# A change to a kernel

A Trainium2 kernel in raw Bass. Each change is traced through the code before it is run; then its result is given, and at the end why.

## The inputs

The reference program's inputs, by name, type and shape:

~~~text
r_dense_features: float32 [1024, 13]
r_sparse_features: int32 [1024, 7]
L0_rec_tokenizers: int32 [10000]
L0_rec_emb_tables: float32 [7, 10000, 64]
L0_rec_dw1: float32 [13, 64]
L0_rec_db1: float32 [64]
L0_rec_dw2: float32 [64, 32]
L0_rec_db2: float32 [32]
L0_rec_sw1: float32 [7, 64, 64]
L0_rec_sb1: float32 [7, 64]
L0_rec_sw2: float32 [7, 64, 32]
L0_rec_sb2: float32 [7, 32]
L0_rec_pw1: float32 [65536, 512]
L0_rec_pb1: float32 [512]
L0_rec_pw2: float32 [512, 1]
L0_rec_pb2: float32 [1]
~~~

## The kernel

This version passes the check below. Parts that the changes do not touch are left out, as marked.

~~~python
from contextlib import ExitStack
import concourse.bass as bass
from concourse import mybir
ALU = mybir.AluOpType
ACT = mybir.ActivationFunctionType
AX_X = mybir.AxisListType.X
F32 = mybir.dt.float32
F32R = mybir.dt.float32r
I32 = mybir.dt.int32
U32 = mybir.dt.uint32
P = 128
def rec_kernel(nc, dense, sparse, tokens, emb, dw1, db1, dw2, db2, sw1, sb1, sw2, sb2, pw1, pb1, pw2, pb2, out):
    B, D_DENSE = dense.shape
    F, CARD, E = emb.shape
    S_OUT = sw2.shape[2]
    C = (F + 1) * S_OUT
    N_HID = pw1.shape[1]
    BT = B // P
    HALF = 512
    NH = B // HALF
    NT = N_HID // P
    N_PAIRS = (F - 1) // 2
    D_PAD = 32
    K_DENSE = D_DENSE + 1
    assert E == sw1.shape[2] == dw1.shape[1] and 2 * E == P and C == 2 * P and dw2.shape[1] == S_OUT == 32
    assert NT * NH == 8 and BT * P == B and BT == 8 and D_DENSE < D_PAD
    INNER, BLOCK, GROUP, SQUARES, PAIRS = "inner", "block", "group", "squares", "pairs"
    ROUNDS = [(INNER, 0, 0, 1), (BLOCK, 32, 0, 4), (INNER, 0, 1, 1)]
    for z in range(1, C // 64):
        ROUNDS += [(BLOCK, 32, z, 4)] + [(INNER, 0, 2 * z + k, 1) for k in range(2 if z < 3 else 0)]
    for k in range(4):
        ROUNDS += [(GROUP, 64, k, 8)]
    for k in range(4):
        ROUNDS += [(GROUP, 128, k, 16)] + [(INNER, 0, 6 + k, 1)] * (k < 2)
    ROUNDS += [(GROUP, 8, 0, 4), (GROUP, 4, 0, 2), (GROUP, 2, 0, 1), (SQUARES, 0, 0, 1), (PAIRS, 1, 0, 1)]
    STEP_ROUND = [r for r, (_, _, _, n) in enumerate(ROUNDS) for _ in range(n)]
    FIRST = [STEP_ROUND.index(r) for r in range(len(ROUNDS))]
    STEPS = len(STEP_ROUND)
    LAST = STEPS - 1
    SQUARE_STEP = LAST - 1
    assert STEPS == 129 and ROUNDS[STEP_ROUND[SQUARE_STEP]][0] == SQUARES
    TOWER_STEPS = (3, 9, 14)
    SPARE = 6
    PARKED_STEPS = (30, 40)
    HEAD_STEP = 60
    FEATURES_NEEDED = {2: (1,), 3: (2,), 6: (3,), 9: (4,), 10: (0,)}
    W_RING = 4
    CHUNK = 1000
    N_CHUNKS = CARD // CHUNK
    TOK_P = 80
    Q = BT * F
    assert CARD % CHUNK == 0 and CARD % TOK_P == 0
    def buffer_of(r):
        return 0 if r == 0 else (r - 1) % 3
    def tile_at(h, j):
        return 4 * (j % 2) + 2 * h + j // 2
    with ExitStack() as ctx:
        def sb(name, shape, dt=F32):
            return ctx.enter_context(nc.sbuf_tensor(name, shape, dt))
        def sem(name):
            return ctx.enter_context(nc.semaphore(name))
        c_dram = nc.dram_tensor("features_dram", (C, B), F32, kind="Internal")
        psum = ctx.enter_context(nc.psum_tensor("psum", [P, 8, HALF], F32))
        query = sb("query", [P, BT, F], I32)
        query_hi = sb("query_hi", [P, BT, F], I32)
        query_lo = sb("query_lo", [P, BT, F], I32)
        query_hi_f = sb("query_hi_f", [P, Q])
        query_lo_f = sb("query_lo_f", [P, Q])
        valid = sb("valid", [P, BT, F])
        found = sb("found", [P, BT, F])
        table_start = sb("table_start", [P, BT, F], I32)
        row = sb("row", [P, BT, F], U32)
        tok = sb("tok", [TOK_P, CARD // TOK_P], I32)
        tok_want = sb("tok_want", [TOK_P, CARD // TOK_P], I32)
# ... lines 75 to 82 left out
        still = sb("still", [P, 2 * P], F32R)
        dense_raw = sb("dense_raw", [P, BT, D_DENSE])
        dense_in = sb("dense_in", [P, BT, D_PAD])
        dense_t = sb("dense_t", [P, 2, P])
        hidden_d = sb("hidden_d", [P, HALF])
        w1_d = sb("w1_d", [P, E])
        w2_d = sb("w2_d", [P, S_OUT])
        w2_lane_d = sb("w2_lane_d", [P, 4, P])
        bias_d = sb("bias_d", [P, 4])
        bias_lane_first = sb("bias_lane_first", [P, 1])
        first_in = sb("first_in", [P, BT, E])
        first_t = sb("first_t", [P, HALF])
        first_hid = hidden_d
        w1_first = sb("w1_first", [P, P])
        w2_first = sb("w2_first", [P, S_OUT])
        w2_lane_first = sb("w2_lane_first", [P, P])
        bias1_first = sb("bias1_first", [P, 1])
        tower_in = sb("tower_in", [P, BT, 2 * N_PAIRS, E])
        w1 = sb("w1", [P, N_PAIRS, E])
        w2 = sb("w2", [P, NH, N_PAIRS, S_OUT])
        bias1 = sb("bias1", [P, NH, N_PAIRS])
        bias2 = sb("bias2", [P, N_PAIRS])
        tower_in_t = sb("tower_in_t", [P, N_PAIRS, B])
        hidden = sb("hidden", [P, NT, B])
        feat = sb("feat", [2 * S_OUT, N_PAIRS, B])
        tok_hi = hidden[:, 0, 0:CHUNK].bitcast(I32)
        tok_lo = hidden[:, 1, 0:CHUNK].bitcast(I32)
# ... lines 110 to 112 left out
        rank_i = tower_in_t[:, 1, 0:CHUNK].bitcast(I32)
        rows = sb("rows", [P, 3, 2, B])
        prod = sb("prod", [P, 2, 2, B])
        x_head = sb("x_head", [P, 2, 2, B], F32R)
        x_tail = sb("x_tail", [P, 2, 2, B], F32R)
        w_ij = sb("w_ij", [P, W_RING, 2, N_HID])
        w_ji = sb("w_ji", [P, W_RING, 2, N_HID])
        w_head = sb("w_head", [P, 2, 2, N_HID], F32R)
        w_tail = sb("w_tail", [P, 2, 2, N_HID], F32R)
        head_b1 = hidden[:, 3, 0:N_HID]
        head_w2 = hidden[:, 3, N_HID:2 * N_HID]
        head_b2 = sb("head_b2", [P, 1])
        bias_row = sb("bias_row", [P, N_HID])
        parked = sb("parked", [P, N_PAIRS, NH, HALF])
        bias_src = parked[:, 0, 1, 0:S_OUT]
# ... lines 128 to 148 left out
        bias_row_loaded = sem("bias_row_loaded")
# ... lines 150 to 167 left out
        first_settled = sem("first_settled")
        first_gathered = sem("first_gathered")
        gathered = [sem(f"gathered_{p}") for p in range(N_PAIRS)]
        dense_transposed = sem("dense_transposed")
# ... lines 172 to 175 left out
        seed_done = sem("seed_done")
        lane_ready = sem("lane_ready")
        lower0_ready = sem("lower0_ready")
        lower1_ready = sem("lower1_ready")
# ... lines 180 to 197 left out
        feat_stored = [sem(f"feat_stored_{n}") for n in range(2 + N_PAIRS)]
        rows_loaded = [sem(f"rows_loaded_{b}") for b in range(3)]
        lower_spread = sem("lower_spread")
        early_w_loaded = [sem(f"early_w_loaded_{u}") for u in range(2)]
# ... lines 202 to 204 left out
        w_summed = sem("w_summed")
        prod_ready = sem("prod_ready")
        w_head_ready = sem("w_head_ready")
        x_head_ready = sem("x_head_ready")
        w_tail_ready = sem("w_tail_ready")
        x_tail_ready = sem("x_tail_ready")
        steps_done = sem("steps_done")
        bank_done = sem("bank_done")
        bank_closed = sem("bank_closed")
        bank_parked = sem("bank_parked")
        bank_summed = sem("bank_summed")
        bias_parked = sem("bias_parked")
        logits_done = sem("logits_done")
        result_ready = sem("result_ready")
        result_stored = sem("result_stored")
        def w_dmas(s):
            kind = ROUNDS[STEP_ROUND[s]][0]
            return {INNER: 4, SQUARES: 2, PAIRS: 2}.get(kind, 3)
        def w_count(s):
            return 16 * sum(w_dmas(n) for n in range(s % W_RING, s + 1, W_RING) if n > 0)
        def row_dmas(r):
            kind, m, _k, _n = ROUNDS[r]
            if r < 2:
                return 0
            if kind in (SQUARES, PAIRS):
                return 2
            return 2 if kind in (INNER, BLOCK) or m == 128 else 5
        def row_count(r):
            return 16 * sum(row_dmas(n) for n in range(r + 1) if buffer_of(n) == buffer_of(r))
        def has_sum(s):
            return ROUNDS[STEP_ROUND[s]][0] != SQUARES
        def sum_count(s):
            return sum(has_sum(n) for n in range(s + 1))
        def has_spread(s):
            return ROUNDS[STEP_ROUND[s]][0] in (INNER, BLOCK, GROUP)
        def spread_count(s):
            return sum(has_spread(n) for n in range(1, s + 1))
        def lower_at(s):
            r = STEP_ROUND[s]
            kind, m, k, n = ROUNDS[r]
            first = {BLOCK: 0, GROUP: k * 2 * n}.get(kind, 0)
            return first + 2 * (s - FIRST[r])
        def lanes(kind, m, upper, lower):
            if kind == BLOCK:
                return [[upper, 32], [8 * lower, 4]]
            by_group = [2 * m * (upper + lower), P // m]
            return [[upper, m], by_group] if m >= 64 else [by_group, [upper, m]]
        def w_rows(first, pattern, width=1):
            return bass.AP(pw1.tensor, first * N_HID, [[s * N_HID, n] for s, n in pattern] + [[1, width * N_HID]])
        def inner_rows(k, u, to):
            base = k * 32 * (C + 1)
            if to is w_ij:
                return w_rows(base + 8 * u * C + 16, [[1, 16], [C, 8]])
            return w_rows(base + 16 * C + 8 * u, [[C, 16], [1, 8]])
        def load_first_weights(eng, u, to):
            eng.dma_start(to[:, 0, u, :], inner_rows(0, u, to)).then_inc(early_w_loaded[u], 16)
        def load_weights(eng, s):
            kind, m, k, _n = ROUNDS[STEP_ROUND[s]]
            slot = s % W_RING
            loaded = w_loaded[slot]
            if kind == INNER:
                for u in range(2):
                    eng.dma_start(w_ij[:, slot, u, :], inner_rows(k, u, w_ij)).then_inc(loaded, 16)
                    eng.dma_start(w_ji[:, slot, u, :], inner_rows(k, u, w_ji)).then_inc(loaded, 16)
                return
            if kind == SQUARES:
                for u in range(2):
                    eng.dma_start(w_ij[:, slot, u, :], w_rows(u * P * (C + 1), [[C + 1, P]])).then_inc(loaded, 16)
                return
            t, tiles = lower_at(s), 1 if kind == PAIRS else 2
            origin = k * 64 * (C + 1) if kind == BLOCK else 0
            shape = GROUP if kind == PAIRS else kind
            for u in range(tiles):
                eng.dma_start(w_ij[:, slot, u, :], w_rows(origin + (t + u) * C + m, lanes(shape, m, 1, C))
                              ).then_inc(loaded, 16)
            eng.dma_start(w_ji[:, slot, 0:tiles, :].rearrange("p u n -> p (u n)"),
                          w_rows(origin + m * C + t, lanes(shape, m, C, 1), tiles)).then_inc(loaded, 16)
        def feat_rows(first, pattern):
            return bass.AP(c_dram, first * B, [[s * B, n] for s, n in pattern] + [[1, B]])
        def load_rows(eng, r):
            kind, m, k, _n = ROUNDS[r]
            b = buffer_of(r)
            if kind == INNER:
                eng.dma_start(rows[:, b, 0, :], feat_rows(32 * k + 16, [[1, 16], [0, 8]])).then_inc(rows_loaded[b], 16)
                eng.dma_start(rows[:, b, 1, :], feat_rows(32 * k, [[0, 4], [1, 32]])).then_inc(rows_loaded[b], 16)
            elif kind == SQUARES:
                for u in range(2):
                    eng.dma_start(rows[:, b, u, :], feat_rows(P * u, [[1, P]])).then_inc(rows_loaded[b], 16)
            elif kind == PAIRS:
                for u in range(2):
                    eng.dma_start(rows[:, b, u, :], feat_rows(1 - u, [[2, P]])).then_inc(rows_loaded[b], 16)
            else:
                first = k * 64 if kind == BLOCK else 0
                eng.dma_start(rows[:, b, 0, :], feat_rows(first + m, lanes(kind, m, 1, 0))).then_inc(rows_loaded[b], 16)
                if kind == BLOCK or m == 128:
                    eng.dma_start(rows[:, b, 1, :], feat_rows(first if kind == BLOCK else k * 32, [[0, 4], [1, 32]])
                                  ).then_inc(rows_loaded[b], 16)
                    return
                for q in range(4):
                    if m == 64:
                        lower = feat_rows(k * 16, [[1, 16], [128, 2]])
                    else:
                        lower = feat_rows(64 * q, [[2 * m, 32 // m], [1, m]])
                    eng.dma_start(rows[32 * q:32 * q + 32, b, 1, :], lower).then_inc(rows_loaded[b], 16)
        def spread_mask(s, u):
            kind, m, _k, _n = ROUNDS[STEP_ROUND[s]]
            t = 2 * (s - FIRST[STEP_ROUND[s]]) + u
            if kind == INNER:
                return [8 * u + lane % 8 for lane in range(32)]
            if kind == BLOCK:
                return [8 * (lane % 4) + t for lane in range(32)]
            if m == 128:
                return [t] * 32
            if m == 64:
                return [2 * t + lane % 2 for lane in range(32)]
            return [lane // m * m + t for lane in range(32)]
        END_ORDER = [6, 7, 4, 5, 0, 1, 2, 3]
        QUARTERS = [(0, 0), (0, 1), (1, 0), (1, 1)]
        def cols(h):
            return slice(h * HALF, (h + 1) * HALF)
        def tower_bank(h):
            return SPARE + h
        block = ctx.enter_context(nc.Block())
        @block.sync
        def _(sp):
            sp.dma_start(dense_raw[:], dense.rearrange("(p t) d -> p t d", t=BT)).then_inc(dense_loaded, 16)
            sp.dma_start(w1_d[0:D_DENSE, :], dw1).then_inc(w1_d_loaded, 16)
            sp.dma_start(w2_d[:], bass.AP(dw2.tensor, 0, [[0, NH], [S_OUT, E], [1, S_OUT]])).then_inc(w2_d_loaded, 16)
            load_first_weights(sp, 0, w_ij)
            sp.dma_start(tok[:], tokens.rearrange("(p n) -> p n", p=TOK_P)).then_inc(tok_loaded, 16)
            load_first_weights(sp, 1, w_ij)
            sp.dma_start(bias_row[0:P:32, :], bass.AP(pb1.tensor, 0, [[0, P // 32], [1, N_HID]])
                         ).then_inc(bias_row_loaded, 16)
            sp.wait_ge(first_zeroed, 1)
            for h in range(NH):
                at = slice(E * h, E * h + E)
                sp.dma_start(w1_first[at, at], sw1[0]).then_inc(first_loaded, 16)
                sp.dma_start(w2_first[at, :], sw2[0]).then_inc(first_loaded, 16)
            load_weights(sp, 1)
            with nc.allow_non_contiguous_dma(reason="a few hundred values"):
                for h in range(NH):
                    sp.dma_start(bias1_first[E * h:E * h + E, :], sb1[0:1].rearrange("f h -> h f")
                                 ).then_inc(first_loaded, 16)
                sp.dma_start(bias_lane_first[:], bass.AP(sb2.tensor, 0, [[1, S_OUT], [0, P // S_OUT], [1, 1]])
                             ).then_inc(first_loaded, 16)
            for s in range(2, W_RING):
                load_weights(sp, s)
            for side in range(2):
                at = slice(E * side, E * side + E)
                sp.dma_start(w1[at, :, :], sw1[1 + side:F:2].rearrange("f e h -> e f h")).then_inc(pairs_loaded, 16)
                for h in range(NH):
                    sp.dma_start(w2[at, h, :, :], sw2[1 + (side + h) % 2:F:2].rearrange("f h o -> h f o")
                                 ).then_inc(pairs_loaded, 16)
            with nc.allow_non_contiguous_dma(reason="a few hundred values"):
                for side in range(2):
                    at = slice(E * side, E * side + E)
                    for h in range(NH):
                        sp.dma_start(bias1[at, h, :], sb1[1 + (side + h) % 2:F:2].rearrange("f h -> h f")
                                     ).then_inc(pairs_loaded, 16)
                    sp.dma_start(bias2[at, :], bass.AP(sb2.tensor, S_OUT, [[1, 2 * S_OUT], [2 * S_OUT, N_PAIRS]])
                                 ).then_inc(pairs_loaded, 16)
            for s in range(W_RING, STEPS):
                sp.wait_ge(w_tail_ready, s + 1 - W_RING)
                load_weights(sp, s)
                if s == HEAD_STEP:
                    for to, values in ((head_b1, pb1), (head_w2, pw2)):
                        sp.dma_start(to, bass.AP(values.tensor, 0, [[0, P], [1, N_HID]])).then_inc(head_loaded, 16)
                    sp.dma_start(head_b2[:], bass.AP(pb2.tensor, 0, [[0, P], [1, 1]])).then_inc(head_loaded, 16)
                late = FIRST[3] + 1
                r = {late - 1: None, late: 3}.get(s, STEP_ROUND[s] if s == FIRST[STEP_ROUND[s]] else None)
                if r is None:
                    continue
                for n in FEATURES_NEEDED.get(r, ()):
                    sp.wait_ge(feat_stored[n], 16)
                if r >= 4:
                    sp.wait_ge(prod_ready, FIRST[r - 2])
                load_rows(sp, r)
                if r in (3, 6, 9):
                    sp.wait_ge(rows_loaded[buffer_of(r)], row_count(r))
            sp.wait_ge(result_ready, 1)
            sp.dma_start(out.rearrange("(p t) -> p t", t=BT), result[:]).then_inc(result_stored, 16)
            sp.wait_ge(result_stored, 16)
        @block.gpsimd
        def _(pool):
            nc.gpsimd.memset(ident[:], 0.0).then_inc(ident_ready, 1)
            pool.wait_ge(ident_ready, 1)
            nc.gpsimd.affine_select(out=ident[:], in_=ident[:], compare_op=ALU.not_equal, fill=1.0, base=0,
                                    pattern=[[-1, P]], channel_multiplier=1).then_inc(ident_ready, 1)
            nc.gpsimd.iota(table_start[:], [[0, BT], [CARD, F]], base=0, channel_multiplier=0
                           ).then_inc(pool_consts, 1)
            nc.gpsimd.iota(tok_want[:], [[1, CARD // TOK_P]], base=0, channel_multiplier=CARD // TOK_P
                           ).then_inc(pool_consts, 1)
            pool.wait_ge(pool_consts, 2)
            pool.wait_ge(w1_d_loaded, 16)
            pool.wait_ge(bias1_d_loaded, 16)
            for q in range(1, 4):
                if q > 1:
                    pool.wait_ge(w1_d_copied, q - 1)
                nc.gpsimd.tensor_copy(w1_d[32 * q:32 * q + D_DENSE, :], w1_d[0:D_DENSE, :]).then_inc(w1_d_copied, 1)
            emb_rows = emb.rearrange("f c e -> (f c) e")
            def gather_first(done):
                for j in range(BT // NH):
                    for h in range(NH):
                        t = tile_at(h, j)
                        pool.indirect_dma_start(
                            out=first_in[:, 2 * j + h, :], out_offset=None, in_=emb_rows,
                            in_offset=bass.IndirectOffsetOnAxis(ap=row[:, t, 0:1], axis=0),
                        ).then_inc(done, 16)
            pool.wait_ge(rows_ready, 1)
            gather_first(first_gathered)
            pool.wait_ge(bad_ready, 1)
            bad = pool.value_load(bad_count[0:1, 0:1], min_val=0, max_val=CARD)
            with pool.If(bad > 0):
                nc.gpsimd.iota(rank_i, [[-1, CHUNK]], base=CARD, channel_multiplier=0).then_inc(rank_ready, 1)
                pool.wait_ge(rank_ready, 1)
                with pool.Fori(0, N_CHUNKS) as ch:
                    chunk = bass.AP(tokens.tensor, ch * CHUNK, [[0, P], [1, CHUNK]])
                    pool.dma_start(tok_all, chunk).then_inc(chunk_loaded, 16)
                    pool.wait_ge(chunk_used, ch + 1)
                pool.wait_ge(rows_fixed, 1)
                gather_first(first_again)
                pool.wait_ge(first_again, BT * 16)
            pool.sem_inc(first_settled, 1)
            for f in range(1, F):
                for t in range(BT):
                    pool.indirect_dma_start(
                        out=tower_in[:, t, f - 1, :], out_offset=None, in_=emb_rows,
                        in_offset=bass.IndirectOffsetOnAxis(ap=row[:, t, f:f + 1], axis=0),
                    ).then_inc(gathered[(f - 1) // 2], 16)
        @block.scalar
        def _(act):
            act.dma_start(query[:], sparse.rearrange("(p t) f -> p t f", t=BT)).then_inc(query_loaded, 16)
            act.dma_start(w1_d[D_DENSE:P:D_PAD, :], bass.AP(db1.tensor, 0, [[0, P // D_PAD], [1, E]])
                          ).then_inc(bias1_d_loaded, 16)
            act.wait_ge(ones_ready, 1)
            nc.scalar.activation(sigmoid_warm[:], ones[0:1, :], ACT.Sigmoid)
            act.dma_start(bias_src[0:P:32, :], bass.AP(db2.tensor, 0, [[0, P // 32], [1, S_OUT]])
                          ).then_inc(bias_src_loaded, 16)
            for u in range(2):
# ... lines 444 to 446 left out
            def split_weights(s):
                if s >= 2:
                    act.wait_ge(steps_done, s - 1)
                if has_sum(s):
                    act.wait_ge(w_summed, sum_count(s))
                else:
                    act.wait_ge(w_loaded[s % W_RING], w_count(s))
                tiles = 1 if s == LAST else 2
                nc.scalar.copy(w_head[:, s % 2, 0:tiles, :], w_ij[:, s % W_RING, 0:tiles, :]).then_inc(w_head_ready, 1)
            def split_products(s):
                act.wait_ge(prod_ready, s + 1)
                tiles = 1 if s == LAST else 2
                nc.scalar.copy(x_head[:, s % 2, 0:tiles, :], prod[:, s % 2, 0:tiles, :]).then_inc(x_head_ready, 1)
            def lower_lanes(u, h, bank):
                act.wait_ge(seed_done, 2 * NH * u + h + 1)
                nc.scalar.activation(prod[:, 0, u, cols(h)], psum[:, bank, :], ACT.Identity, bias=bias_d[:, u:u + 1]
                                     ).then_inc(lower1_ready if u else lower0_ready, 1)
            def lower_rows(h):
                act.wait_ge(seed_done, 3 * NH + h + 1)
                nc.scalar.activation(rows[:, 0, 1, cols(h)], psum[:, 4 + h, :], ACT.Identity, bias=bias_d[:, 3:4]
                                     ).then_inc(lane_ready, 1)
            def early_heads(n):
                u, h = QUARTERS[n]
                if n < 3:
                    act.wait_ge(early_prod, n + 1)
                else:
                    act.wait_ge(prod_ready, 1)
                ins = nc.scalar.copy(x_head[:, 0, u, cols(h)], prod[:, 0, u, cols(h)])
                if n < 3:
                    ins.then_inc(early_head, 1)
                else:
                    ins.then_inc(x_head_ready, 1)
# ... lines 479 to 491 left out
            lower_rows(1)
            act.wait_ge(lane_ready, NH)
            act.dma_start(feat_rows(0, [[1, S_OUT]]), rows[0:S_OUT, 0, 1, :]).then_inc(feat_stored[0], 16)
            act.wait_ge(first_loaded, 7 * 16)
            nc.scalar.copy(w2_lane_first[:].rearrange("p (r q) -> p r q", r=S_OUT),
                           w2_first[:].unsqueeze(2).to_broadcast([P, S_OUT, P // S_OUT])).then_inc(w2_first_ready, 1)
            act.wait_ge(first_done, 1)
            nc.scalar.copy(first_t[:], psum[:, 6, :]).then_inc(first_t_ready, 1)
# ... lines 500 to 502 left out
            for h in range(NH):
                act.wait_ge(first_done, 3 + h)
                nc.scalar.activation(rows[:, 0, 0, cols(h)], psum[:, 6 + h, :], ACT.Identity,
                                     bias=bias_lane_first[:]).then_inc(first_lane_ready, 1)
            split_weights(1)
            act.wait_ge(first_prod, 1)
            nc.scalar.copy(x_head[:, 1, :, cols(0)], prod[:, 1, :, cols(0)]).then_inc(first_head, 1)
            act.wait_ge(prod_ready, 2)
            nc.scalar.copy(x_head[:, 1, :, cols(1)], prod[:, 1, :, cols(1)]).then_inc(x_head_ready, 1)
            act.wait_ge(first_lane_ready, NH)
            act.dma_start(feat_rows(S_OUT, [[1, S_OUT]]), rows[0:P:4, 0, 0, :]).then_inc(feat_stored[1], 16)
            def tower_inputs(p):
                for h in range(NH):
                    act.wait_ge(transposed, NH * p + h + 1)
                    nc.scalar.copy(tower_in_t[:, p, cols(h)], psum[:, tower_bank(h), :]).then_inc(in_t_ready, 1)
            def tower_hidden(p):
                act.wait_ge(pairs_loaded, 12 * 16)
                for h in range(NH):
                    act.wait_ge(layer1_done, 4 * p + 2 * h + 2)
                    nc.scalar.activation(hidden[:, p, cols(h)], psum[:, tower_bank(h), :], ACT.Relu,
                                         bias=bias1[:, h, p:p + 1]).then_inc(hidden_ready, 1)
            def tower_features(p):
                for h in range(NH):
                    act.wait_ge(layer2_done, 4 * p + 2 * h + 2)
                    at = slice(2 * S_OUT * h, 2 * S_OUT * h + 2 * S_OUT)
                    nc.scalar.activation(feat[:, p, cols(h)], psum[at, tower_bank(h), :], ACT.Identity,
                                         bias=bias2[at, p:p + 1]).then_inc(feat_ready, 1)
                act.wait_ge(feat_ready, NH * (p + 1))
                act.dma_start(feat_rows(64 * (p + 1), [[1, 64]]), feat[:, p, :]).then_inc(feat_stored[2 + p], 16)
            for s in range(2, STEPS):
                p = TOWER_STEPS.index(s - 1) if s - 1 in TOWER_STEPS else None
                if p is not None:
                    for n in range(NH):
                        act.wait_ge(bank_closed, NH * p + n + 1)
                        nc.scalar.copy(parked[:, p, n, :], psum[:, SPARE + n, :]).then_inc(bank_parked, 1)
                split_weights(s)
                if p is not None:
                    tower_inputs(p)
                split_products(s)
                if p is not None:
                    tower_hidden(p)
                    tower_features(p)
            act.wait_ge(head_loaded, 48)
            act.wait_ge(logits_done, BT)
            nc.scalar.activation(result[:], logits[:], ACT.Sigmoid, bias=head_b2[:]).then_inc(result_ready, 1)
        @block.vector
        def _(dve):
            chain = [0]
            def link(ins):
                chain[0] += 1
                ins.then_inc(dve_step, 1)
                dve.wait_ge(dve_step, chain[0])
            v = nc.vector
            def upper_product(n):
                u, h = QUARTERS[n]
                dve.wait_ge(seed_done, NH + h + 1)
                if u:
                    dve.wait_ge(lower1_ready, h + 1)
                else:
                    dve.wait_ge(lower0_dve if h else lower0_ready, 1)
                v.scalar_tensor_tensor(out=prod[:, 0, u, cols(h)], in0=psum[:, 6 + h, :], scalar=bias_d[:, 2:3],
                                       in1=prod[:, 0, u, cols(h)], op0=ALU.add, op1=ALU.mult
                                       ).then_inc(early_prod if n < 3 else prod_ready, 1)
            def early_sum(u):
                dve.wait_ge(early_w_loaded[u], 2 * 16)
                v.tensor_tensor(w_ij[:, 0, u, :], w_ij[:, 0, u, :], w_ji[:, 0, u, :], ALU.add
                                ).then_inc(w_summed if u else early_w_sum, 1)
# ... lines 570 to 577 left out
            dve.wait_ge(query_loaded, 16)
            link(v.tensor_scalar(valid[:], query[:], 0.0, None, ALU.is_ge))
            link(v.scalar_tensor_tensor(out=valid[:], in0=query[:], scalar=float(CARD - 1), in1=valid[:],
                                        op0=ALU.is_le, op1=ALU.mult))
# ... lines 582 to 593 left out
            v.tensor_copy(bias_line[64:65].rearrange("p (a r) -> p a r", r=8),
                          bias_src[64:65, 16:32].unsqueeze(2).to_broadcast([1, 16, 8])).then_inc(bias_src_ready, 1)
            v.tensor_copy(bias_line[96:97].rearrange("p (a r) -> p a r", r=S_OUT),
                          bias_src[96:97].unsqueeze(1).to_broadcast([1, P // S_OUT, S_OUT])).then_inc(bias_src_ready, 1)
            dve.wait_ge(w2_d_loaded, 16)
            v.tensor_copy(w2_lane_d[:, 0, :].rearrange("p (q r) -> p q r", r=8),
# ... lines 600 to 602 left out
            dve.wait_ge(dense_layer1, 4)
            v.tensor_scalar(hidden_d[:, 2 * P:HALF], psum[:, 3, 0:2 * P], 0.0, None, ALU.max
                            ).then_inc(hidden_d_ready, 1)
            dve.wait_ge(bias_d_done, 1)
            v.tensor_copy(bias_d[:], psum[:, 4, 0:4]).then_inc(bias_d_ready, 1)
            v.tensor_copy(w2_lane_d[:, 1, :].rearrange("p (q r) -> p q r", r=8),
                          w2_d[:, 8:16].unsqueeze(1).to_broadcast([P, P // 8, 8])).then_inc(w2_lane_ready, 1)
            v.tensor_copy(w2_lane_d[:, 3, :].rearrange("p (q r) -> p q r", r=S_OUT),
                          w2_d[:].unsqueeze(1).to_broadcast([P, P // S_OUT, S_OUT])).then_inc(w2_lane_ready, 1)
            def sum_weights(s):
                tiles = 1 if s == LAST else 2
                slot = s % W_RING
                flat = "p u n -> p (u n)"
                dve.wait_ge(w_loaded[slot], w_count(s))
                v.tensor_tensor(w_ij[:, slot, 0:tiles].rearrange(flat), w_ij[:, slot, 0:tiles].rearrange(flat),
                                w_ji[:, slot, 0:tiles].rearrange(flat), ALU.add).then_inc(w_summed, 1)
            def weight_tails(s):
                tiles = 1 if s == LAST else 2
                dve.wait_ge(w_head_ready, s + 1)
                v.tensor_tensor(w_tail[:, s % 2, 0:tiles, :], w_ij[:, s % W_RING, 0:tiles, :],
                                w_head[:, s % 2, 0:tiles, :].bitcast(F32), ALU.subtract).then_inc(w_tail_ready, 1)
            def product_tails(s):
                tiles = 1 if s == LAST else 2
                dve.wait_ge(x_head_ready, s + 1)
                v.tensor_tensor(x_tail[:, s % 2, 0:tiles, :], prod[:, s % 2, 0:tiles, :],
                                x_head[:, s % 2, 0:tiles, :].bitcast(F32), ALU.subtract).then_inc(x_tail_ready, 1)
            def spread_lower(s):
                r = STEP_ROUND[s]
                b = buffer_of(r)
                if s >= 2:
                    dve.wait_ge(x_tail_ready, s - 1)
                if r >= 2:
                    dve.wait_ge(rows_loaded[b], row_count(r))
                if not has_spread(s):
                    return
                for u in range(2):
                    ins = v.stream_shuffle(prod[:, s % 2, u, :], rows[:, b, 1, :], spread_mask(s, u))
                ins.then_inc(lower_spread, 1)
            def multiply(s):
                kind = ROUNDS[STEP_ROUND[s]][0]
                b = buffer_of(STEP_ROUND[s])
                if kind == SQUARES:
                    ins = v.tensor_tensor(prod[:, s % 2], rows[:, b], rows[:, b], ALU.mult)
                elif kind == PAIRS:
                    ins = v.tensor_tensor(prod[:, s % 2, 0, :], rows[:, b, 0, :], rows[:, b, 1, :], ALU.mult)
                else:
                    dve.wait_ge(lower_spread, spread_count(s))
                    ins = v.tensor_tensor(prod[:, s % 2], prod[:, s % 2],
                                          rows[:, b, 0:1, :].to_broadcast([P, 2, B]), ALU.mult)
                ins.then_inc(prod_ready, 1)
            def early_tails(n):
                u, h = QUARTERS[n]
                if n < 3:
                    dve.wait_ge(early_head, n + 1)
                else:
                    dve.wait_ge(x_head_ready, 1)
                ins = v.tensor_tensor(x_tail[:, 0, u, cols(h)], prod[:, 0, u, cols(h)],
                                      x_head[:, 0, u, cols(h)].bitcast(F32), ALU.subtract)
                if n < 3:
                    ins.then_inc(early_tail, 1)
                else:
                    ins.then_inc(x_tail_ready, 1)
            def add_parked(p):
                for n in range(NH):
                    dve.wait_ge(bank_parked, NH * p + n + 1)
                    link(v.tensor_tensor(parked[:, 0, n, :], parked[:, 0, n, :], parked[:, p, n, :], ALU.add))
# ... lines 669 to 693 left out
            sum_weights(1)
            dve.wait_ge(lane_ready, NH)
            spread_lower(1)
            dve.wait_ge(bad_ready, 1)
            bad = dve.value_load(bad_count[0:1, 0:1], min_val=0, max_val=CARD)
            with dve.If(bad > 0):
                gen = [0]
                def glink(ins):
                    gen[0] += 1
                    ins.then_inc(gen_step, 1)
                    dve.wait_ge(gen_step, gen[0])
# ... lines 705 to 712 left out
                with dve.Fori(0, N_CHUNKS) as ch:
# ... lines 714 to 730 left out
                    dve.wait_ge(gen_step, ch * per_chunk + (before + per_chunk - 1))
                    v.tensor_scalar(rank, rank, -float(CHUNK), None, ALU.add).then_inc(gen_step, 1)
                    dve.wait_ge(gen_step, ch * per_chunk + (before + per_chunk))
                    dve.sem_inc(chunk_used, 1)
                end = before + per_chunk * N_CHUNKS
                best3 = best[:].rearrange("p (t f) -> p t f", f=F)
                v.tensor_scalar(valid[:], best3, 0.0, None, ALU.is_gt).then_inc(gen_step, 1)
                v.tensor_scalar(found[:], best3, -1.0, float(CARD), ALU.mult, ALU.add).then_inc(gen_step, 1)
                dve.wait_ge(gen_step, end + 2)
                v.tensor_tensor(found[:], found[:], valid[:], ALU.mult).then_inc(gen_step, 1)
                dve.wait_ge(gen_step, end + 3)
                dve.wait_ge(first_gathered, BT * 16)
                v.tensor_tensor(row[:], found[:], table_start[:], ALU.add).then_inc(rows_fixed, 1)
            dve.wait_ge(lower_spread, 1)
# ... lines 745 to 782 left out
        def _(pe):
            def keep_warm(n, bank):
                for _n in range(n):
                    pe.matmul(psum[:, bank, 0:2 * P], warm[:, 0:P], warm[:], start=True, stop=True)
# ... lines 787 to 809 left out
            def seeds(side, bank_0, bank_1):
                for h, bank in enumerate((bank_0, bank_1)):
                    at = slice(E * h, E * h + E)
                    pe.matmul(psum[:, bank, :], w2_lane_d[at, side, :], hidden_d[at, :], start=True, stop=True
                              ).then_inc(seed_done, 1)
# ... lines 815 to 820 left out
            TERMS = ((w_head, x_head), (w_tail, x_head), (w_head, x_tail))
            def product(bank, term, parity, u, start=False, stop=False):
                w, x = TERMS[term]
                return pe.matmul(psum[:, bank, :], x[:, parity, u, bank * P:(bank + 1) * P], w[:, parity, u, :],
                                 start=start, stop=stop)
            def step_products(step, parity, closing=False):
                pe.wait_ge(w_head_ready, step + 1)
                if isinstance(step, int) and step == 1:
                    pe.wait_ge(first_head, 1)
                    for u in range(2):
                        for bank in range(NT):
                            product(bank, 0, parity, u)
                pe.wait_ge(x_head_ready, step + 1)
                for u in range(2):
                    for bank in range(NT if isinstance(step, int) and step == 1 else 0, 8):
                        product(bank, 0, parity, u)
                pe.wait_ge(w_tail_ready, step + 1)
                for u in range(2):
                    for bank in range(8):
                        product(bank, 1, parity, u)
                pe.wait_ge(x_tail_ready, step + 1)
                if closing:
                    for bank in (6, 7):
                        product(bank, 2, parity, 0)
                        product(bank, 2, parity, 1, stop=True).then_inc(bank_closed, 1)
                for u in range(2):
                    for bank in range(6 if closing else 8):
                        ins = product(bank, 2, parity, u)
                ins.then_inc(steps_done, 1)
            FIRST_HALF, SECOND_HALF = (0, 1, 2, 3), (4, 5)
            def add_zeros(n):
                for _n in range(n):
                    pe.matmul(psum[:, 0, 0:2 * P], still[:, 0:P], still[:], start=False, stop=False)
            pe.wait_ge(bias_row_loaded, 16)
            pe.wait_ge(lower0_ready, 1)
            pe.wait_ge(lower0_dve, 1)
            for bank in FIRST_HALF:
                at = slice(32 * bank, 32 * bank + 1)
                pe.matmul(psum[:, bank, :], warm[at, 0:P].bitcast(F32), bias_row[at, :], start=True, stop=False)
            pe.wait_ge(still_ready, 1)
            add_zeros(4)
            pe.wait_ge(early_w_head, 1)
            pe.wait_ge(early_head, 1)
            for bank in FIRST_HALF:
                product(bank, 0, 0, 0)
            add_zeros(1)
            pe.wait_ge(early_w_tail, 1)
            for bank in FIRST_HALF:
                product(bank, 1, 0, 0)
            pe.wait_ge(lower1_ready, NH)
            pe.wait_ge(w2_lane_ready, 4)
            seeds(3, 4, 5)
            pe.wait_ge(prod_ready, 1)
            pe.wait_ge(tok_checked, 1)
            pe.matmul(psum[0:1, 7, 0:1], tok_bad_any[:], ones[0:TOK_P, :], start=True, stop=True
                      ).then_inc(bad_summed, 1)
            pe.wait_ge(w_head_ready, 1)
            pe.wait_ge(early_head, 3)
            for bank in FIRST_HALF:
                product(bank, 0, 0, 1)
            pe.wait_ge(w_tail_ready, 1)
            for bank in FIRST_HALF:
                product(bank, 1, 0, 1)
            pe.wait_ge(early_tail, 1)
            for bank in FIRST_HALF:
                product(bank, 2, 0, 0)
            pe.wait_ge(prod_ready, 1)
            pe.wait_ge(first_gathered, BT * 16)
            pe.wait_ge(first_settled, 1)
            for j in range(4):
                ins = pe.transpose(psum[:, 6, j * P:(j + 1) * P],
                                   first_in[:, 2 * j:2 * j + 2, :].rearrange("p t e -> p (t e)"), ident[:])
            ins.then_inc(first_done, 1)
            pe.wait_ge(lane_ready, NH)
            for bank in SECOND_HALF:
                for term in range(2):
                    product(bank, term, 0, 0, start=term == 0)
            pe.wait_ge(x_head_ready, 1)
            pe.wait_ge(first_loaded, 7 * 16)
            pe.wait_ge(first_t_ready, 1)
            pe.wait_ge(bad_ready, 1)
            pe.matmul(psum[:, 7, :], w1_first[:], first_t[:], start=True, stop=True).then_inc(first_done, 1)
            for term in range(2):
                for bank in SECOND_HALF:
                    product(bank, term, 0, 1)
            pe.wait_ge(early_tail, 2)
            for bank in SECOND_HALF:
                product(bank, 2, 0, 0)
            pe.wait_ge(w2_first_ready, 1)
            pe.wait_ge(first_hid_ready, 1)
            for h in range(NH):
                at = slice(E * h, E * h + E)
                pe.matmul(psum[:, 6 + h, :], w2_lane_first[at, :], first_hid[at, :], start=True, stop=True
                          ).then_inc(first_done, 1)
            pe.wait_ge(early_tail, 3)
            for bank in FIRST_HALF:
                product(bank, 2, 0, 1)
            pe.wait_ge(x_tail_ready, 1)
            for bank in SECOND_HALF:
                product(bank, 2, 0, 1)
            for bank in (6, 7):
                pe.wait_ge(first_lane_ready, bank - 5)
                for u in range(2):
                    for term in range(3):
                        ins = product(bank, term, 0, u, start=u == 0 and term == 0)
            ins.then_inc(steps_done, 1)
            def transposes(p):
                pe.wait_ge(gathered[p], 2 * BT * 16)
                for h in range(NH):
                    pe.wait_ge(bank_parked, NH * p + h + 1)
                    for j in range(BT // NH):
                        slots = tower_in[:, tile_at(h, j), 2 * p:2 * p + 2, :].rearrange("p s e -> p (s e)")
                        ins = pe.transpose(psum[:, tower_bank(h), j * P:(j + 1) * P], slots, ident[:])
                    ins.then_inc(transposed, 1)
            def layer1(p):
                for h in range(NH):
                    pe.wait_ge(in_t_ready, NH * p + h + 1)
                    for side in range(2):
                        at, to = E * side, E * ((side + h) % 2)
                        pe.matmul(psum[to:to + E, tower_bank(h), :], w1[at:at + E, p, :],
                                  tower_in_t[at:at + E, p, cols(h)], start=True, stop=True).then_inc(layer1_done, 1)
            def layer2(p):
                for h in range(NH):
                    pe.wait_ge(hidden_ready, NH * p + h + 1)
                    for side in range(2):
                        at, to = E * ((side + h) % 2), 2 * S_OUT * h + S_OUT * side
                        pe.matmul(psum[to:to + S_OUT, tower_bank(h), :], w2[at:at + E, h, p, :],
                                  hidden[at:at + E, p, cols(h)], start=True, stop=True).then_inc(layer2_done, 1)
            def tower_step(p, step, parity):
                low = [(term, u, bank) for term in range(3) for u in range(2) for bank in range(SPARE)]
                def others(first, last):
                    for n in range(first, last):
                        if n == 0:
                            pe.wait_ge(w_head_ready, step + 1)
                            pe.wait_ge(x_head_ready, step + 1)
                        elif n == 12:
                            pe.wait_ge(w_tail_ready, step + 1)
                        elif n == 24:
                            pe.wait_ge(x_tail_ready, step + 1)
                        term, u, bank = low[n]
                        product(bank, term, parity, u)
                a, b, c = (24, 29, 33) if p == 0 else (12, 20, 28)
                others(0, a)
                transposes(p)
                others(a, b)
                layer1(p)
                others(b, c)
                layer2(p)
                others(c, 36)
                for h in range(NH):
                    pe.wait_ge(feat_ready, NH * p + h + 1)
                    for term in range(3):
                        for u in range(2):
                            ins = product(SPARE + h, term, parity, u, start=term == 0 and u == 0)
                ins.then_inc(steps_done, 1)
            for step in range(1, 16):
                if step in TOWER_STEPS:
                    pe.wait_ge(pairs_loaded, 12 * 16)
                    tower_step(TOWER_STEPS.index(step), step, step % 2)
                else:
                    step_products(step, step % 2, closing=step + 1 in TOWER_STEPS)
            with pe.Fori(8, SQUARE_STEP // 2) as it:
                for parity in range(2):
                    step_products(it * 2 + parity, parity)
            for step in range(SQUARE_STEP // 2 * 2, SQUARE_STEP):
                step_products(step, step % 2)
            pe.wait_ge(w_tail_ready, SQUARE_STEP + 1)
            pe.wait_ge(x_tail_ready, SQUARE_STEP + 1)
            for bank in END_ORDER:
                for term in range(3):
                    product(bank, term, SQUARE_STEP % 2, 0)
            pe.wait_ge(w_tail_ready, LAST + 1)
            pe.wait_ge(x_tail_ready, LAST + 1)
            LEFT = [(parity, u, term) for parity, u in ((SQUARE_STEP % 2, 1), (LAST % 2, 0)) for term in range(3)]
            for bank in END_ORDER:
                for parity, u, term in LEFT:
                    ins = product(bank, term, parity, u, stop=(parity, u, term) == LEFT[-1])
                ins.then_inc(bank_done, 1)
_INS = ["r_dense_features", "r_sparse_features", "L0_rec_tokenizers", "L0_rec_emb_tables", "L0_rec_dw1",
        "L0_rec_db1", "L0_rec_dw2", "L0_rec_db2", "L0_rec_sw1", "L0_rec_sb1", "L0_rec_sw2", "L0_rec_sb2",
        "L0_rec_pw1", "L0_rec_pb1", "L0_rec_pw2", "L0_rec_pb2"]
def kernel(**inputs):
# ... lines 1003 to 1007 left out
    for name in _INS:
        a = np.ascontiguousarray(inputs[name])
        arrays[f"in_{name}"] = a
        args.append(nc.dram_tensor(f"in_{name}", a.shape, mybir.dt.from_np(a.dtype), kind="ExternalInput").ap())
    out = nc.dram_tensor("out_probability", (arrays["in_r_dense_features"].shape[0],), F32, kind="ExternalOutput").ap()
# ... lines 1013 to 1016 left out
~~~

## The check

Each version is built for the chip and then run in the instruction-level simulator with its race detector on. The run must end, and the outputs must be finite and agree with the reference within bounds. A version can fail by a data race, a semaphore race, a deadlock, NaN or inf, wrong values, a read of memory that it has not written, or a refusal by the build. The simulator fills memory that was never written with NaN and refuses most reads of bytes that still belong to an earlier tile. The race detector takes semaphore waits and drains, with what follows from them, as order. Queue order serves between TensorE's matmuls and transposes, except in the row-tile case below; on another engine it does not order a compute instruction's write after an earlier compute instruction's read, whatever the distance. It also counts as data races, when nothing orders them, two engines on one PSUM bank and 32-partition quadrant, reads included; two matmuls from different row tiles of one tiling mode into one bank and quadrant; and two Pool instructions in which different Q7 cores both read or both write the same 16 partitions, the cores being counted from each operand's start partition. A wait on an engine's compute instruction covers its earlier compute instructions. Most reads of SBUF or PSUM bytes last written under another tensor's name are refused, padding included.

## Change 1, to the kernel above

~~~diff
--- before.py
+++ after.py
@@ -39,11 +39,12 @@
     LAST = STEPS - 1
     SQUARE_STEP = LAST - 1
     assert STEPS == 129 and ROUNDS[STEP_ROUND[SQUARE_STEP]][0] == SQUARES
-    TOWER_STEPS = (3, 9, 14)
+    TOWER_STEPS = (4, 9, 14)
     SPARE = 6
     PARKED_STEPS = (30, 40)
     HEAD_STEP = 60
-    FEATURES_NEEDED = {2: (1,), 3: (2,), 6: (3,), 9: (4,), 10: (0,)}
+    FEATURES_NEEDED = {2: (1,), 4: (2,), 6: (3,), 9: (4,), 10: (0,)}
+    DIRECT_ROUND = 3
     W_RING = 4
     CHUNK = 1000
     N_CHUNKS = CARD // CHUNK
@@ -226,6 +227,8 @@
             kind, m, _k, _n = ROUNDS[r]
             if r < 2:
                 return 0
+            if r == DIRECT_ROUND:
+                return 2 * P // S_OUT
             if kind in (SQUARES, PAIRS):
                 return 2
             return 2 if kind in (INNER, BLOCK) or m == 128 else 5
@@ -331,10 +334,10 @@
             sp.dma_start(w1_d[0:D_DENSE, :], dw1).then_inc(w1_d_loaded, 16)
             sp.dma_start(w2_d[:], bass.AP(dw2.tensor, 0, [[0, NH], [S_OUT, E], [1, S_OUT]])).then_inc(w2_d_loaded, 16)
             load_first_weights(sp, 0, w_ij)
+            sp.dma_start(bias_row[0:P:32, :], bass.AP(pb1.tensor, 0, [[0, P // 32], [1, N_HID]])
+                         ).then_inc(bias_row_loaded, 16)
             sp.dma_start(tok[:], tokens.rearrange("(p n) -> p n", p=TOK_P)).then_inc(tok_loaded, 16)
             load_first_weights(sp, 1, w_ij)
-            sp.dma_start(bias_row[0:P:32, :], bass.AP(pb1.tensor, 0, [[0, P // 32], [1, N_HID]])
-                         ).then_inc(bias_row_loaded, 16)
             sp.wait_ge(first_zeroed, 1)
             for h in range(NH):
                 at = slice(E * h, E * h + E)
@@ -347,6 +350,7 @@
                                  ).then_inc(first_loaded, 16)
                 sp.dma_start(bias_lane_first[:], bass.AP(sb2.tensor, 0, [[1, S_OUT], [0, P // S_OUT], [1, 1]])
                              ).then_inc(first_loaded, 16)
+            sp.wait_ge(first_gathered, BT * 16)
             for s in range(2, W_RING):
                 load_weights(sp, s)
             for side in range(2):
@@ -365,21 +369,22 @@
                                  ).then_inc(pairs_loaded, 16)
             for s in range(W_RING, STEPS):
                 sp.wait_ge(w_tail_ready, s + 1 - W_RING)
+                if s == FIRST[DIRECT_ROUND] + 2:
+                    sp.wait_ge(rows_loaded[buffer_of(DIRECT_ROUND)], row_count(DIRECT_ROUND))
                 load_weights(sp, s)
                 if s == HEAD_STEP:
                     for to, values in ((head_b1, pb1), (head_w2, pw2)):
                         sp.dma_start(to, bass.AP(values.tensor, 0, [[0, P], [1, N_HID]])).then_inc(head_loaded, 16)
                     sp.dma_start(head_b2[:], bass.AP(pb2.tensor, 0, [[0, P], [1, 1]])).then_inc(head_loaded, 16)
-                late = FIRST[3] + 1
-                r = {late - 1: None, late: 3}.get(s, STEP_ROUND[s] if s == FIRST[STEP_ROUND[s]] else None)
-                if r is None:
+                r = STEP_ROUND[s]
+                if s != FIRST[r] or r == DIRECT_ROUND:
                     continue
                 for n in FEATURES_NEEDED.get(r, ()):
                     sp.wait_ge(feat_stored[n], 16)
                 if r >= 4:
                     sp.wait_ge(prod_ready, FIRST[r - 2])
                 load_rows(sp, r)
-                if r in (3, 6, 9):
+                if r in (6, 9):
                     sp.wait_ge(rows_loaded[buffer_of(r)], row_count(r))
             sp.wait_ge(result_ready, 1)
             sp.dma_start(out.rearrange("(p t) -> p t", t=BT), result[:]).then_inc(result_stored, 16)
@@ -528,6 +533,13 @@
                     nc.scalar.activation(feat[:, p, cols(h)], psum[at, tower_bank(h), :], ACT.Identity,
                                          bias=bias2[at, p:p + 1]).then_inc(feat_ready, 1)
                 act.wait_ge(feat_ready, NH * (p + 1))
+                if p == 0:
+                    b = buffer_of(DIRECT_ROUND)
+                    for q in range(P // S_OUT):
+                        act.dma_start(rows[S_OUT * q:S_OUT * q + S_OUT, b, 1, :], feat[0:S_OUT, p, :]
+                                      ).then_inc(rows_loaded[b], 16)
+                        act.dma_start(rows[q:P:P // S_OUT, b, 0, :], feat[S_OUT:2 * S_OUT, p, :]
+                                      ).then_inc(rows_loaded[b], 16)
                 act.dma_start(feat_rows(64 * (p + 1), [[1, 64]]), feat[:, p, :]).then_inc(feat_stored[2 + p], 16)
             for s in range(2, STEPS):
                 p = TOWER_STEPS.index(s - 1) if s - 1 in TOWER_STEPS else None
@@ -884,6 +896,10 @@
             pe.wait_ge(early_tail, 1)
             for bank in FIRST_HALF:
                 product(bank, 2, 0, 0)
+            pe.wait_ge(lane_ready, NH)
+            for bank in SECOND_HALF:
+                for term in range(2):
+                    product(bank, term, 0, 0, start=term == 0)
             pe.wait_ge(prod_ready, 1)
             pe.wait_ge(first_gathered, BT * 16)
             pe.wait_ge(first_settled, 1)
@@ -891,10 +907,6 @@
                 ins = pe.transpose(psum[:, 6, j * P:(j + 1) * P],
                                    first_in[:, 2 * j:2 * j + 2, :].rearrange("p t e -> p (t e)"), ident[:])
             ins.then_inc(first_done, 1)
-            pe.wait_ge(lane_ready, NH)
-            for bank in SECOND_HALF:
-                for term in range(2):
-                    product(bank, term, 0, 0, start=term == 0)
             pe.wait_ge(x_head_ready, 1)
             pe.wait_ge(first_loaded, 7 * 16)
             pe.wait_ge(first_t_ready, 1)
@@ -959,7 +971,7 @@
                             pe.wait_ge(x_tail_ready, step + 1)
                         term, u, bank = low[n]
                         product(bank, term, parity, u)
-                a, b, c = (24, 29, 33) if p == 0 else (12, 20, 28)
+                a, b, c = 12, 20, 28
                 others(0, a)
                 transposes(p)
                 others(a, b)
~~~

### Trace

1. The hunks in order.
 - Constants: `TOWER_STEPS` (3,9,14) becomes (4,9,14). In `FEATURES_NEEDED`, key 3 becomes key 4. `DIRECT_ROUND = 3` is new.
 - `row_dmas(3)` returns 2*128//32 = 8 (`rows_loaded[2]`).
 - SP start: the `bias_row` load moves ahead of `tok` and the second early weight load.
 - SP gains `wait_ge(first_gathered, BT * 16)` before weights 2 and 3.
 - SP loop: a wait on `rows_loaded[2]` at s = FIRST[3]+2, the `late` logic is gone, round 3 is skipped, and the round-3 completion wait is gone.
 - ACT `tower_features(0)`: eight DMAs from `feat` to `rows[:, 2]`.
 - PE: the `lane_ready` wait and the u=0, term 0 and 1 products of banks 4 and 5 move before the bank-6 transposes.
 - `tower_step`: a, b, c = 12, 20, 28 for every p.

2. Rounds and steps. Round 0 is step 0; round 1 (BLOCK) 1-4; round 2 (INNER, k=1) 5; round 3 (BLOCK, k=1) 6-9; round 4 is 10; round 5 is 11; round 6 is 12-15. Buffers are 0,0,1,2,0,1,2. The sum is still 129, since `ROUNDS` is untouched.

3. Are the direct values correct? The former `load_rows(3)` had first=64, m=32. Upper lane p took feature 96+p//4 and lower lane p took 64+p%32. The new lower DMA puts `feat[0:32, 0]` at lanes 32q+i, which is feature 64+i. The new upper DMA puts `feat[32:64, 0]` at lanes q+4i, which is feature 96+i. `feat_rows(64 * (p + 1), [[1, 64]])` confirms that `feat` partition i is feature 64+i. Both sides are [32, 1024] F32 and partitions come from dim 0 alone, as the Trainium skill's SBUF page requires. The values are the same.

4. Are the counts right? Four values of q with two DMAs each give 8*16 = 128. `row_count(3)` sums buffer 2 up to r=3, hence 128; `row_count(6)` = 160. DVE's `spread_lower(6)` waits for 128, a full completion of all eight. The skill's DMA page says only the full count means landed, and that holds here because no other DMA can add to that semaphore yet.

5. Could round 6's increments meet a wait meant for round 3? SP loads round 6 at s=12 after `wait_ge(prod_ready, FIRST[4])` = 10, so `multiply(9)` and DVE's waits in steps 6-9 have passed. SP itself waited for 128 at s=8, so its increments follow ACT's. The same waits order round 6's writes of buffer 2 after the direct writes and the DVE reads. Closed.

6. Who else uses buffer 2 or `feat` before? Printed rounds 0-2 use buffers 0 and 1. `feat[:, 0]` is written once, and `act.wait_ge(feat_ready, NH * (p + 1))` = 2 precedes the DMAs. No printed line overwrites it later. Lines 128 to 148 are left out, so an alias there is unseen.

7. Round 4, s=10: INNER k=2 reads features 64 to 95 from DRAM. SP waits for `feat_stored[2]` and `prod_ready` >= 5. Step 4's multiply, the last buffer-0 reader on DVE, is the fifth. Could overwriting buffer 0 meet the store of `feat_stored[0]`, which reads `rows[0:S_OUT, 0, 1, :]`? That semaphore is waited for only at round 10. SP does wait for `feat_stored[1]` at s=5 and for `feat_stored[2]` before this load. Both are later DMAs of the same ACT queue. For the source side the skill's DMA page says that when a later descriptor completes on an engine's queue, earlier ones have finished reading; both later stores use outer sizes 32 and 64, so they run on the same 16 engines. Closed. Round 5 at s=11 comes after those waits and needs `prod_ready` >= 6, the multiply of round 2.

8. Tower at step 4. PE step 3 is called with closing true (3+1 in the tuple), so `bank_closed` reaches 2. ACT at s=5 copies banks 6 and 7 to `parked`, then `split_weights(5)` waits for `steps_done` 4, supplied by step 3. `tower_inputs(0)` needs `transposed`. PE issues the transposes after n=0..11, which need only `w_head_ready` and `x_head_ready` 5. Those come from ACT's s=4. n=12..19 need `w_tail_ready` 5; layer 1 needs `in_t_ready`; n=20..27 includes n=24, `x_tail_ready` 5; then layer 2.

9. Is there a cycle? ACT between `tower_inputs` and `tower_hidden` waits for `prod_ready` 6, the multiply of step 5. That takes `rows_loaded[1]`, loaded by SP at s=5 after `feat_stored[1]`, and no round-3 data. DVE then meets `rows_loaded[2]` at step 6. To fill it ACT needs layer 2 of tower 0, which needs tails of step 4 only, and `spread_lower(6)` itself first waits for `x_tail_ready` 5. The DVE loop's ordering is in the left-out lines 745 to 782. The printed waits hold no cycle: step 6 waits for the tower, and the tower waits for `multiply(5)` at most.

10. SP at s=8: `w_tail_ready` 5, then `rows_loaded[2]` >= 128. ACT at s=5 needs weights 5, loaded already at s=5, and weights 6 and 7 are issued too. Nothing in s=5 needs weights 8. Closed.

11. Slots in the tower step. Parity is now 0. ACT rewrites `w_head[:, 0]` at s=6 after `steps_done` 5, posted by the last product of step 4. `x_head[:, 0]` follows it on ACT, and the tails follow `w_head_ready` 7 and `x_head_ready` 7. No overwrite can reach step 4's operands.

12. SP's early wait for `first_gathered` = 128. Eight gathers give 128, and `first_again` is a separate semaphore. Pool's gathers need `rows_ready`, `w1_d_loaded`, `bias1_d_loaded` and the `w1_d_copied` chain. The printed SP load of `w1_d`, which feeds these, comes before the wait, and so do `w2_d`, `tok` and weights 0 and 1. `pairs_loaded` and weights 2 and 3 are needed only by step-2 and tower code. The setting of `rows_ready` lies in left-out lines, but the printed query work on DVE depends on ACT's load. `bias_row` has its own semaphore, so its move is neutral.

13. Moved PE products. Banks 4 and 5 use columns 512..767, quarter (0,1), n=1. PE has already waited for `early_head` 3, `early_w_head` 1 and `early_w_tail` 1. Bank access: ACT's `lower_rows` reads banks 4 and 5, and `lane_ready` 2 marks both reads done before start=True rewrites them. Could `lane_ready` now hang PE before the transposes? `lower_rows` needs `seed_done` 7 and 8, from `seeds(3, 4, 5)` already issued. ACT's printed `first_done` wait comes after `lower_rows(1)`. Lines 479 to 491 are left out, but nothing printed ties them to the transposes. The u=1 products later accumulate with start False in the same banks, so the sums are kept. The removed later `lane_ready` wait is implied by the earlier one.

14. The step-3 bank close marks stop on banks 6 and 7; the tower then overwrites these with start=True, and products restart there after `feat_ready`. The closed part sits in `parked[:, 0]`. Before `add_parked` the order is on `bank_parked`, whose counts do not depend on the step. The result is the same sum split one step later.

15. Weighing. No fault follows from the printed lines. The riskiest new access is ACT's DMA into `rows[:, 2]`, read by `spread_lower(6)` and by multiply; the 128-count wait closes it, and SP's wait at s=8 with `prod_ready` 10 closes its reuse. The residual risk is a hang in the unseen DVE order. The forecast is a pass.

Verdict before the run: it passes the check (chance of passing: 85 in 100).

### Result

The version passed the check.

## Why change 1 passed

A near version failed with a data race:

~~~text
RaceCondition: Single-core race (core 0)
READ(features_dram) without proper synchronization with prior op WRITE(features_dram) that updates feat_stored_2 to 16, but this READ only waited on feat_stored_2 >= 0. Both are SDMA packets (numbered per (queue, engine) ring, over the whole run, in the order their producers registered them): prior is packets on HWDGE queue of Activation (qActDynamicHW) engines 0,1,2,3,4,5,6,7,8,9,10,11,12,13,14,15 (#15 on engine 0); current is packets on HWDGE queue of SP (qSPDynamicHW) engines 0,1,2,3,4,5,6,7,8,9,10,11,12,13,14,15 (#60 on engine 0): different DMA queues, and nothing but a waited semaphore or [cut]
[cut]
~~~

From that version to this one:

~~~diff
--- before.py
+++ after.py
@@ -44,5 +44,5 @@
     PARKED_STEPS = (30, 40)
     HEAD_STEP = 60
-    FEATURES_NEEDED = {2: (1,), 6: (3,), 9: (4,), 10: (0, 2)}
+    FEATURES_NEEDED = {2: (1,), 4: (2,), 6: (3,), 9: (4,), 10: (0,)}
     DIRECT_ROUND = 3
     W_RING = 4
@@ -897,4 +897,8 @@
             for bank in FIRST_HALF:
                 product(bank, 2, 0, 0)
+            pe.wait_ge(lane_ready, NH)
+            for bank in SECOND_HALF:
+                for term in range(2):
+                    product(bank, term, 0, 0, start=term == 0)
             pe.wait_ge(prod_ready, 1)
             pe.wait_ge(first_gathered, BT * 16)
@@ -904,8 +908,4 @@
                                    first_in[:, 2 * j:2 * j + 2, :].rearrange("p t e -> p (t e)"), ident[:])
             ins.then_inc(first_done, 1)
-            pe.wait_ge(lane_ready, NH)
-            for bank in SECOND_HALF:
-                for term in range(2):
-                    product(bank, term, 0, 0, start=term == 0)
             pe.wait_ge(x_head_ready, 1)
             pe.wait_ge(first_loaded, 7 * 16)
~~~

The weakest place is round 4, the first round to read tower 0's features back from `features_dram`. Its `load_rows` at s=10 reads rows 80 to 95 and 64 to 95. ACT writes those rows in the store that follows the eight direct DMAs, and that store increments `feat_stored[2]`.

Before the change, `FEATURES_NEEDED` held `3: (2,)`. Round 3's load therefore waited for the store, and SP reached round 4 later in its own stream. Round 3 now skips SP's load, so the entry has to move. `4: (2,)` makes SP wait for 16 before it issues the round-4 load.

SP's new wait for `rows_loaded` at s=8 covers only the direct copies, not the store behind them.

The near version had `10: (0, 2)`, so nothing waited for `feat_stored[2]` before rounds 4 and 5. The message reports that: a READ of `features_dram` on SP's queue that waited only on `feat_stored_2 >= 0`, against ACT's store. The reading load is likely round 4's, since the message does not name the instruction.

The deciding rule is in the message (different DMA queues, and "nothing but a waited semaphore or", where the print is cut) and in the Trainium skill's DMA page, which has a dependent DMA wait for the first one's completion semaphore. How the near version would behave on a chip: not run.

The trace in hindsight. The forecast was right. Step 7 decided it: round 4 reads from DRAM at s=10 and "SP waits for `feat_stored[2]`". Steps 3 to 5 recount correctly: lanes 64+p%32 and 96+p//4, counts 128 and 160.

Step 12 is false in "weights 2 and 3 are needed only by step-2 and tower code". Weights 3 feed step 3, which is now an ordinary closing step, because the tower moved to step 4.

Steps 6, 9, 12 and 13 met left-out lines. The pass settles for the simulator their doubts about aliases, DVE order, `rows_ready` and the lines before `lower_rows(1)`.

Step 15 ranks the `rows[:, 2]` copies as riskiest. The near run shows the `features_dram` read broke when its wait was misplaced.

To carry over. When a load that carried a semaphore wait is replaced by a direct copy, find the next DMA that reads the same DRAM rows and check that it waits for the store itself, not only for the direct copies.
